# A change to a kernel

A Trainium2 kernel in raw Bass. Each change is traced through the code before it is run; then its result is given, and at the end why.

## The inputs

From the reference program:

~~~python
kernel_name = 'mk_vit_tower_cls_d1_tok_img256_r4_f965d7'
~~~

The reference program's inputs, by name, type and shape:

~~~text
x: float32 [32, 64, 64, 3]
cls_tok: float32 [1, 1, 64]
L0_tok_fc0_w: float32 [3, 32]
L0_tok_fc0_b: float32 [32]
L0_tok_sw0: float32 [32, 32, 20, 20]
L0_tok_cw0: float32 [32, 32]
L0_tok_cb0: float32 [32]
L0_tok_sw1: float32 [32, 32, 20, 20]
L0_tok_cw1: float32 [32, 32]
L0_tok_cb1: float32 [32]
L0_tok_sw2: float32 [32, 32, 20, 20]
L0_tok_cw2: float32 [32, 32]
L0_tok_cb2: float32 [32]
L0_tok_sw3: float32 [32, 32, 20, 20]
L0_tok_cw3: float32 [32, 32]
L0_tok_cb3: float32 [32]
L0_tok_fc1_w: float32 [32, 64]
L0_tok_fc1_b: float32 [64]
L0_tok_fc2_w: float32 [64, 1]
L0_tok_fc2_b: float32 [1]
L0_attn_w_qkv: float32 [64, 192]
L0_attn_b_qkv: float32 [192]
L0_attn_w_proj: float32 [64, 64]
L0_attn_b_proj: float32 [64]
L0_ffn_gate_w: float32 [64, 64]
L0_ffn_lattice_weights: float32 [64, 64, 64]
L0_ffn_out_w: float32 [64, 64]
L0_ffn_out_b: float32 [64]
L0_ffn_ln_g: float32 [64]
L0_ffn_ln_b: float32 [64]
~~~

## The kernel

This version passes the check below. Parts that the changes do not touch are left out, as marked.

~~~python
from contextlib import ExitStack
import concourse.bass as bass
from concourse import mybir
NIMG, GRID, CH, MODES, LAYERS = 32, 64, 32, 20, 4
FC = 64
RI = 2
B4 = 4
NG = 4
GIMG = B4 * NG
PASSES = NIMG // GIMG
PIX = GRID * GRID
BANK = 512
KYG = MODES // B4
KXD = MODES // B4
MIXB = KYG * KXD
KOUT = RI * MODES
Q = 32
OCT = 8
NOCT = GIMG // OCT
ROUNDS = GIMG // 2
SPW = KYG * KOUT
N_MIX = (MIXB + 3) // 4
SETS = 2
RING = 5
SLOT = [0, 1, 2, 3, 4]
LAST = MODES - B4
SPARE = 3
PIXELS_IN_INVERSE = [[], [], [], [2], [3], [0, 1], [4, 5], [6, 7, 8, 9, 10, 11]]
PIXELS_AFTER = [[], [12], [], [], [13], [], [], [14], [], [], [15], [], [], [], [], []]
PIXEL_ORDER = [k for slot in PIXELS_IN_INVERSE + PIXELS_AFTER for k in slot]
def head_pair(k):
    return (2, 4, 6)[k % 3]
def head_banks(p):
    return 2 if p == PASSES - 1 else 1
def pair_of(k):
    return (0, 4, 6)[(k - 2) % 3]
def columns_done(k):
    return max(k, 1)
def pixels_done(k):
    return max(PIXEL_ORDER.index(i) for i in range(k + 1)) + 1
FB = 4
EXPAND_AT = 4
BIAS = CH
DH0 = CH + 1
EH0 = DH0 + KOUT
TABLE = EH0 + 4 * Q
ROWN = 64
TOK = GRID + 1
HEADS, HD = 8, 8
EXPERTS, TOPK = 64, 6
RADIUS = 32
EH = EXPERTS // 2
EPS = 1e-5
NT = NIMG * TOK
BC = 4
NC = NIMG // BC
CT = BC * TOK
NZ = 5
ZT = NT // NZ
VH = HD + 1
LW = EXPERTS + 2
SENTINEL = -3.0e38
LB = 8
LK = NIMG // LB
PAIRS = EXPERTS // 2
OUTPUT_AT = [84, 104, 136]
PROJECT_AT = [n + 2 * i for n in OUTPUT_AT for i in range(LB // BC)]
ADD_AT = [n + 2 for n in PROJECT_AT]
CENTRE_AT = [n + 6 for n in OUTPUT_AT]
FINISH_AT = [n + 12 for n in OUTPUT_AT]
ZR = 6
LN_STEP = 13
ROWS_AT, CHOICE_AT, PARTS_AT = 26, 32, 40
TAIL_STEPS = 52
CHOICE_PAIRS = [None] + [[first + s * span // 12 for s in range(13)] for first, span in ((0, 12), (13, 14), (28, 12))]
# ... lines 76 to 87 left out
class Count:
    def __init__(self, sem, per_turn, unit=1, credit=0):
        self.sem, self.stride, self.unit, self.credit = sem, per_turn * unit, unit, credit
class Steps:
    def __init__(self, eng):
        self.eng, self.turn = eng, 0
    def wait(self, count, done):
        value = self.turn * count.stride + done * count.unit + count.credit
        if value > 0:
            self.eng.wait_ge(count.sem, value)
    def next(self):
        self.turn += 1
def vit_kernel(nc, coords_w, coords_c, expand0, fc0_t, tables, spec_w, fc1_w, fc1_b, fc2_w, fc2_b,
# ... lines 101 to 104 left out
    with ctx:
        def sb(name, shape, dt=F32):
            return ctx.enter_context(nc.sbuf_tensor(name, shape, dt))
        def sem(name):
            return ctx.enter_context(nc.semaphore(name))
        X = sb("X", [128, NG, B4, 4, 4, GRID])
        XC = sb("XC", [128, GIMG, 2, GRID])
        WORK = sb("WORK", [128, 2 * 5120])
        SPEC = sb("SPEC", [128, KYG, MODES, RI * GIMG])
        SW = sb("SW", [128, RING, B4, MODES * CH])
        MIXED = sb("MIXED", [128, MIXB * 128])
        S0 = sb("S0", [128, NOCT * SPW])
        work, spec_mem = WORK[:], SPEC[:].rearrange("p a b c -> p (a b c)")
        pieces = [SW[:, i] for i in range(RING)]
        XPS = sb("XPS", [128, SPARE * 1024])
        pixel_homes = ([work[:, 8192:9216], work[:, 9216:10240]] + [XPS[:, 1024 * i:1024 * i + 1024] for i in range(SPARE)]
                       + [MIXED[:, 1024 * i:1024 * i + 1024] for i in range(3)]
                       + [work[:, 1024 * i:1024 * i + 1024] for i in range(6)] + [XPS[:, 0:1024], XPS[:, 1024:2048]])
        XP = [home.rearrange("p (h u c v) -> p h u c v", h=2, c=CH, v=2) for home in pixel_homes]
        Z = [work[:, at:at + 1024].rearrange("p (y c v) -> p y c v", c=CH, v=2) for at in (8192, 9216, 6144, 7168)]
        COORDS = work[:, 8192:10240].rearrange("p (s h u c v) -> p s h u c v", s=NOCT, h=2, c=CH, v=2)
        ZC = work[:, 0:2048].rearrange("p (s y c v) -> p s y c v", s=NOCT, c=CH, v=2)
        G = work[:, 0:8192].rearrange("p (s b h o v) -> p s b h o v", s=2, b=B4, o=CH, v=2)
        MODE = [m.rearrange("p (y k o) -> p y k o", y=2, o=2 * CH)
                for m in (work[:, 8192:8192 + 2 * MODES * CH], spec_mem[:, 0:2 * MODES * CH])]
        FH = work[:, 4096:8192].rearrange("p (r n) -> p r n", n=BANK)
        HO = work[:, 8192:10240].rearrange("p (a b) -> p a b", a=4)
        DW = sb("DW", [128, 2, 2 * Q])
        EW = sb("EW", [128, 2 * GRID])
        ident = sb("ident", [128, 128])
        TABLES = sb("TABLES", [128, LAYERS, TABLE])
        E0 = sb("E0", [128, OCT, 128])
        F0 = sb("F0", [CH, OCT, Q])
        W0 = sb("W0", [128, OCT, CH])
        W1 = sb("W1", [128, FC])
        B1 = sb("B1", [128, 1])
        W2 = sb("W2", [128, CH])
        B2 = sb("B2", [128, 1])
        WQKVZ, WP = sb("WQKV", [128, 5 * GRID]), sb("WP", [GRID, GRID])
        WQKV = WQKVZ[0:GRID]
        BQK, BV, BP = sb("BQK", [128, 2]), sb("BV", [TOK, GRID]), sb("BP", [TOK, GRID])
        GATE, WO, OB = sb("GATE", [GRID, EXPERTS]), sb("WO", [128, GRID]), sb("OB", [TOK, GRID])
        LNG, LNB = sb("LNG", [TOK, GRID]), sb("LNB", [TOK, GRID])
        HM = sb("HM", [128, HEADS // 2])
        OUTSIDE = sb("OUTSIDE", [TOK, TOK])
        BAND4 = sb("BAND4", [TOK, 4 * TOK])
        T1 = work[:, 0:5120].rearrange("p (s a b) -> p s a b", s=2, a=KOUT)
        TR = work[:, 5120:10240].rearrange("p (r a b c) -> p r a b c", r=2, a=B4, b=MODES)
        PSALL = ctx.enter_context(nc.psum_tensor("PSALL", [128, 8, BANK], F32))
        PS = [PSALL[:, i, :] for i in range(8)]
        spec_bank, mix_bank = PS[2:4], PS[6:8]
        first_consts, consts = sem("columns_dft_loaded"), sem("consts_loaded")
        psum_zeroed, ring_zeroed = sem("psum_zeroed"), sem("weights_ring_zeroed")
        NF = GIMG * FB // 2
        xp_ready, c_full = Count(sem("pixels_on_partitions"), GIMG), Count(sem("columns_full"), columns_done(GIMG - 1))
# ... lines 160 to 165 stand in the diff
        stored = [Count(sem(f"modes_stored{g}"), 1, unit=16) for g in range(NG)]
        straight_in = Count(sem("first_modes_copied"), 1, unit=16 * (KXD + 1))
        pool_straight_in = Count(sem("first_modes_copied_by_pool"), 1, unit=16 * (KXD - 1))
        loaded = [None] + [Count(sem(f"modes_loaded{g}"), 1, unit=32) for g in range(1, NG)]
        ih_full, g_ready = Count(sem("inverse_rows_full"), 2 * NG), Count(sem("inverse_rows_ready"), 4 * NG, credit=4)
        x_full, x_ready = Count(sem("x_full"), 4 * NG, credit=16), Count(sem("x_ready"), 4 * NG, credit=16)
        c0_full, z0_ready = Count(sem("coords_columns_full"), 1), Count(sem("coords_rows_on_partitions"), NOCT)
        s0_full, s0_ready = Count(sem("coords_spectrum_full"), 1), Count(sem("coords_spectrum_ready"), 1)
        w0_full, w0_ready = Count(sem("fc0_pointwise_full"), 1), Count(sem("fc0_pointwise_ready"), 1)
        xw_in, xc_in = Count(sem("coords_pixels_loaded"), 1, unit=16), Count(sem("coords_loaded"), 1, unit=16)
        fc1_full, fc1_ready = Count(sem("fc1_full"), NF), Count(sem("fc1_ready"), NF)
        fc2_full, fc2_ready = Count(sem("fc2_full"), GIMG), Count(sem("fc2_ready"), GIMG)
        ho_out = Count(sem("hidden_stored"), NG, unit=128)
        arena = X[:].rearrange("p g b q c w -> p (g b q c w)")
        H = arena[0:TOK, 0:2048].rearrange("p (b d) -> p b d", b=NIMG)
        Y = arena[0:TOK, 2048:6144].rearrange("p (b t d) -> p b t d", b=NIMG, t=2)
        TMP = arena[0:TOK, 6144:8192].rearrange("p (b d) -> p b d", b=NIMG)
        YT = arena[:, 8192:8192 + NT]
        QTW = arena[:, 10272:10272 + NT + 128]
        QT = QTW[:, 0:NT]
        KT = arena[:, 12352:12352 + NT]
        V = T1[0:TOK, 0].rearrange("p a b -> p (a b)")[:, 0:NIMG * HEADS * VH].rearrange("p (b h e) -> p b h e", b=NIMG, h=HEADS)
        VZ = T1[:, 0].rearrange("p a b -> p (a b)")
        O = T1[0:TOK, 1].rearrange("p a b -> p (a b)")[:, 0:2048].rearrange("p (b d) -> p b d", b=NIMG)
        modes_mem = TR.rearrange("p r a b c -> p (r a b c)")
        sw_mem = SW[:].rearrange("p a b c -> p (a b c)")
        KM = sw_mem[:, 8320:8320 + HEADS * CT].rearrange("p (r h t) -> p r h t", r=2, h=HEADS // 2)
        HT = HEADS * TOK
        PR = sw_mem[0:TOK, 0:4 * HT].rearrange("p (r h t) -> p r h t", r=4, h=HEADS)
        PTZ = sw_mem[:, 4 * HT:6 * HT].rearrange("p (r h t) -> p r h t", r=2, h=HEADS)
        PT = PTZ[0:TOK]
        NV = TMP
        OT = MIXED[0:GRID, 0:2 * CT].rearrange("p (r t) -> p r t", r=2)
        LG = arena[0:TOK, 14272:14272 + NIMG * LW].rearrange("p (b e) -> p b e", b=NIMG)
        LR = MIXED[0:TOK, 640:640 + NIMG * LW].rearrange("p (b e) -> p b e", b=NIMG)
        SC = XC[0:TOK].rearrange("p b c w -> p (b c w)").rearrange("p (b e) -> p b e", b=NIMG)
        SC3 = [m.rearrange("p (b g t e) -> p b g t e", b=LB, g=2, t=3)
               for m in (arena[0:TOK, 10272:10272 + LB * 6 * EH], arena[0:TOK, 12352:12352 + LB * 6 * EH])]
        F = SC
        ZX = modes_mem[:, NT:NT + ZR * ZT].rearrange("p (r t) -> p r t", r=ZR)
        LT = modes_mem[:, 0:NT]
        PARTS3 = sw_mem[:, 0:NT].bitcast(BF16).rearrange("p (g t) -> p g t", g=2)
        REST = sw_mem[:, 6 * HT + 1024:6 * HT + 1024 + 2 * NT].rearrange("p (g t) -> p g t", g=2)
        WE = spec_mem[:, 0:EXPERTS // 2 * GRID].rearrange("p (e d) -> p e d", d=GRID)
        SEL = sw_mem[:, 6 * HT:6 * HT + 1024].bitcast(BF16).rearrange("p (e n) -> p e n", n=128)
        SQ = T1[0:TOK].rearrange("p s a b -> p (s a b)")[:, 0:NIMG * GRID].rearrange("p (b d) -> p b d", b=NIMG)
        M8 = spec_mem[0:TOK, 2560:2560 + NIMG * 8].rearrange("p (b e) -> p b e", b=NIMG)
        smx = sb("smx", [TOK, NIMG, HEADS])
        emx = sb("emx", [TOK, NIMG, HEADS])
        rden = sb("rden", [TOK, NIMG, HEADS])
        st = sb("st", [TOK, 4, NIMG])
        h_in, last_h_in, tail_w = sem("tokens_loaded"), sem("last_tokens_loaded"), sem("tail_weights_loaded")
        middle_h_in, wide_zeroed = sem("middle_tokens_loaded"), sem("qkv_rows_zeroed")
        hidden_tokens = hid_scr.rearrange("p g b (h w) -> h (p g b) w", w=GRID)
        probs_zeroed = sem("lower_probabilities_zeroed")
        we_in, sel_ready, zeros_set = sem("expert_weights_loaded"), sem("selector_ready"), sem("part_zeros_set")
        nv_full, nv_ready, em_ready, nw_ready = sem("outside_full"), sem("outside_ready"), sem("exp_max_ready"), sem("outside_weighed")
        ones_set = sem("ones_set")
        high_ready, rest_ready, mid_ready, lo_ready = sem("high_ready"), sem("rest_ready"), sem("middle_ready"), sem("low_ready")
        dve_step = sem("dve_step")
        var_ready, dev_ready = sem("variance_ready"), sem("deviation_ready")
        centred, squared, y_ready = sem("centred"), sem("squared"), sem("layernorm_ready")
        hb_ready, hl_ready, ob_ready = sem("residual_and_bias_ready"), sem("residual_and_shift_ready"), sem("output_bias_ready")
        sum_ready, mean_ready, square_sum_ready = sem("sums_ready"), sem("means_ready"), sem("square_sums_ready")
        inverse_ready, half_ready = sem("inverse_deviations_ready"), sem("first_half_normalized")
        top_ready, weight_ready = sem("top_scores_ready"), sem("score_weights_ready")
        chosen, weighed, ln_ready, scaled = sem("chosen"), sem("chosen_weighed"), sem("last_layernorm_ready"), sem("last_scaled")
        yt_full, yt_ready = sem("yt_full"), sem("yt_ready")
        q_full, q_ready = sem("q_full"), sem("q_ready")
        k_full, k_ready = sem("k_full"), sem("k_ready")
        v_full, v_ready = sem("v_full"), sem("v_ready")
        km_ready, s_full, s_ready = sem("masked_keys_ready"), sem("scores_full"), sem("scores_ready")
        max_ready, sub_ready, exp_ready = sem("max_ready"), sem("shifted_ready"), sem("exp_ready")
        pt_full, pt_ready = sem("pt_full"), sem("pt_ready")
        o_full, o_ready = sem("o_full"), sem("o_ready")
        ot_full, ot_ready = sem("ot_full"), sem("ot_ready")
        pj_full, pj_ready = sem("projected_full"), sem("projected_ready")
        lg_full, lg_ready = sem("logits_full"), sem("logits_ready")
        le_ready, lx_ready, sc_ready = sem("shifted_logits_ready"), sem("exp_logits_ready"), sem("expert_scores_ready")
        st_full = sem("st_full")
        gt_full, gt_ready = sem("gate_rows_full"), sem("gate_rows_ready")
        bc_full, zx_ready, zx_used = sem("broadcast_full"), sem("zx_ready"), sem("zx_used")
        lt_full, lt_ready = sem("lt_full"), sem("lt_ready")
        f_full, f_ready = sem("ffn_full"), sem("ffn_ready")
# ... lines 250 to 255 stand in the diff
                          MIXED[NG * x:128:2 * NG, d * MODES * CH:(d + 1) * MODES * CH]
                          ).then_inc(count.sem, 16)
        def tail_sync(sp):
            sp.dma_start(H[1:TOK, NIMG - B4:], hidden_tokens[:, NIMG - B4:]).then_inc(last_h_in, 16)
            sp.dma_start(WE, w_expert).then_inc(we_in, 16)
            for k in range(LK):
                a = slice(k * LB, (k + 1) * LB)
                if k < LK - 1:
                    sp.wait_ge(out_ready, k + 1)
                else:
                    sp.wait_ge(last_ready, 1)
                sp.dma_start(out.rearrange("b t d -> t b d")[:, a], TMP[:, a]).then_inc(out_stored, 16)
            sp.wait_ge(out_stored, 16 * LK)
        def tail_tensor(pe):
            pe.wait_ge(tail_w, 16 * TAIL_LOADS)
            pe.wait_ge(wide_zeroed, 1)
            def transposes(c, src, width, dst, full):
                for i in range(BC):
                    m = pe.transpose(dst[0:width, i * TOK:(i + 1) * TOK], src(c * BC + i), ident[0:TOK, 0:TOK])
                m.then_inc(full, 1)
            def qkv(c):
                pe.wait_ge(yt_ready, c + 1)
                x = YT[:, c * CT:(c + 1) * CT]
                if c:
                    pe.wait_ge(q_ready, c)
                pe.matmul(PS[2][:, 0:CT], WQKVZ[:, 0:2 * GRID], x, start=True, stop=True).then_inc(q_full, 1)
                if c:
                    pe.wait_ge(k_ready, c)
                pe.matmul(PS[3][:, 0:CT], WQKVZ[:, 2 * GRID:4 * GRID], x, start=True, stop=True).then_inc(k_full, 1)
                if c:
                    pe.wait_ge(v_ready, c)
                for i in range(BC):
                    b = c * BC + i
                    m = pe.matmul(PS[4][0:TOK, i * GRID:(i + 1) * GRID], YT[0:GRID, b * TOK:(b + 1) * TOK],
                                  WQKV[:, 4 * GRID:5 * GRID], start=True, stop=True)
                m.then_inc(v_full, 1)
            def outside_sums(c):
                pe.wait_ge(v_ready, c + 1)
                if c >= 2:
                    pe.wait_ge(nv_ready, c - 1)
                pe.matmul(PS[5 + c % 2][0:TOK, 0:BC * GRID].rearrange("p (b h e) -> p b h e", b=BC, h=HEADS), OUTSIDE[:],
                          V[:, c * BC:(c + 1) * BC, :, 0:HD], start=True, stop=True).then_inc(nv_full, 1)
            for i in range(6):
                pe.matmul(PS[7], ident[:], TABLES[:, :, 0:128], start=True, stop=True)
            for c in range(NC + 2):
                if c < NC:
                    pe.wait_ge(y_ready, c * BC // LB + 1)
                    if c >= 2:
                        pe.wait_ge(yt_ready, c - 1)
                    transposes(c, lambda b: Y[:, b, 0, :], GRID, PS[c % 2], yt_full)
# ... lines 306 to 356 left out
            def gate_rows(c):
                if c == 0:
                    pe.wait_ge(pj_ready, (ROWS_AT - 5) // BC)
                elif c == 1:
                    pe.wait_ge(pj_ready, (ROWS_AT - 5) // BC + 1)
                elif c == 2:
# ... lines 363 to 458 left out
        def tail_scalar(act):
            act.wait_ge(tail_w, 16 * TAIL_LOADS)
            def feature_rows(c, rows, done):
                act.wait_ge(yt_full, done + c + 1)
                nc.scalar.copy(YT[0:rows, c * CT:(c + 1) * CT], PS[c % 2][0:rows, 0:CT]).then_inc(yt_ready, 1)
# ... lines 464 to 495 left out
            def gate_rows_out(c):
                act.wait_ge(gt_full, c + 1)
                nc.scalar.copy(YT[:, c * CT:(c + 1) * CT], (PS[7] if c < 2 else PS[0])[:, 0:CT]).then_inc(gt_ready, 1)
            def gate_logits_out(c):
# ... lines 500 to 502 left out
                nc.scalar.copy(LG[:, c * BC:(c + 1) * BC, 0:EXPERTS],
                               (PS[7] if c < 2 else PS[1])[0:TOK, 0:BC * EXPERTS].rearrange("p (b e) -> p b e", b=BC)).then_inc(lg_ready, 1)
            def high_part(c):
                t = slice(c * CT, (c + 1) * CT)
                act.wait_ge(st_full, c + 1)
                nc.scalar.copy(PARTS3[0:3 * EH, :, t], PSALL[0:3 * EH, 6:8, 0:CT]).then_inc(high_ready, 1)
            def middle_part(c):
                t = slice(c * CT, (c + 1) * CT)
                act.wait_ge(rest_ready, c + 1)
                nc.scalar.copy(PARTS3[0:2 * EH, :, t], REST[0:2 * EH, :, t]).then_inc(mid_ready, 1)
            for i in range(TAIL_STEPS):
# ... lines 514 to 525 left out
                if i >= LAG and i - LAG < NIMG:
# ... lines 527 to 530 left out
                    nc.scalar.copy(PT[:, b % 2].rearrange("p (a h) t -> p a (h t)", a=2), PTP[0:TOK]).then_inc(pt_ready, 1)
# ... lines 532 to 546 left out
            for z in range(NZ):
# ... lines 548 to 557 left out
                nc.scalar.copy(LT[:, z * ZT:(z + 1) * ZT], PS[4 + z % 2][:, 0:ZT]).then_inc(lt_ready, 1)
            deviation(2, LK - 1)
        def outside_sums_out(act, c):
            act.wait_ge(nv_full, c + 1)
            nc.scalar.copy(NV[:, c * BC:(c + 1) * BC, :], PS[5 + c % 2][0:TOK, 0:BC * GRID].rearrange("p (b d) -> p b d", b=BC)
                           ).then_inc(nv_ready, 1)
        def turn_out(act, c):
            act.wait_ge(ot_full, c + 1)
            nc.scalar.copy(OT[:, c % 2, :], PS[7][0:GRID, 0:CT]).then_inc(ot_ready, 1)
# ... lines 567 to 672 left out
        def tail_vector(dve):
# ... lines 674 to 700 left out
            def in_head(m):
                if m in (9, 10):
                    if m == 9:
                        dve.wait_ge(fc1_full.sem, fc1_full.stride + GIMG)
# ... lines 705 to 870 left out
        def _(sp):
# ... lines 872 to 881 left out
            turn, passes = Steps(sp), Steps(sp)
# ... lines 883 to 897 left out
            def layer(p, l):
# ... lines 899 to 905 left out
                for n in range(1, NG):
                    sp.dma_start(spec_scr[n].rearrange("x j m -> j x m"),
                                 MIXED[n:128:NG].rearrange("j (x m) -> j x m", x=KXD)).then_inc(stored[n].sem, 16)
                for n in range(1, NG):
# ... lines 910 to 917 left out
            for p in range(PASSES):
                for l in range(LAYERS):
# ... lines 920 to 923 left out
                    turn.next()
                    if l + 1 < LAYERS or p + 1 < PASSES:
                        load_pieces((l + 1) % LAYERS)
                for n in range(NG):
                    if p == PASSES - 1 and n == 1:
                        sp.wait_ge(ho_out.sem, ho_out.stride)
                        sp.dma_start(H[0:1], cls_rows).then_inc(h_in, 16)
                        sp.dma_start(H[1:TOK, 0:GIMG], hidden_tokens[:, 0:GIMG]).then_inc(h_in, 16)
                    if p == PASSES - 1 and n == NG - 1:
                        sp.wait_ge(ho_out.sem, ho_out.stride + 128 * n)
                        sp.dma_start(H[1:TOK, GIMG:NIMG - B4], hidden_tokens[:, GIMG:NIMG - B4]).then_inc(middle_h_in, 16)
                    passes.wait(fc2_ready, B4 * (n + 1))
# ... lines 936 to 940 left out
                passes.next()
            sp.wait_ge(ho_out.sem, PASSES * NG * 128)
            tail_sync(sp)
        @block.tensor
        def _(pe):
# ... lines 946 to 948 left out
            pe.wait_ge(first_consts, 32)
            pe.wait_ge(consts, 16 * CONST_LOADS)
            turn, cols, passes, firsts = Steps(pe), Steps(pe), Steps(pe), Steps(pe)
            def dft_columns(banks, pixels):
                for i in range(2):
                    for h in range(2):
                        for j in range(2):
                            for p in range(4):
                                m = pe.matmul(banks[p][64 * j:64 * j + 64, 256 * i:256 * i + 256], DW[Q * p:Q * p + Q, h, :],
                                              pixels[i][Q * p:Q * p + Q, h, 4 * j:4 * j + 4].rearrange("p u c v -> p c u v"),
                                              start=(h == 0), stop=(h == 1), skip_group_check=True, tile_position=(Q * p, 64 * j))
                return m
            def two_columns():
                cols.wait(xp_ready, pixels_done(1))
                dft_columns(PS[4:8], XP[0:2]).then_inc(c_full.sem, 1)
            def columns(s):
                if s < GIMG:
                    cols.wait(xp_ready, pixels_done(s))
                    if s == 2:
                        turn.wait(x_ready, -1)
                    else:
                        cols.wait(z_ready, max(s - 2, 2))
                if s > 2:
                    cols.wait(half_full, s - 2)
                for h in range(2):
                    for j in range(2):
                        for image, p in ((s, 0), (s, 2), (s - 1, 1), (s - 1, 3)):
                            if 2 <= image < GIMG:
                                m = pe.matmul(PS[pair_of(image) + p // 2][64 * j:64 * j + 64, p % 2 * 256:p % 2 * 256 + 256],
                                              DW[Q * p:Q * p + Q, h, :],
                                              XP[image][Q * p:Q * p + Q, h, 4 * j:4 * j + 4].rearrange("p u c v -> p c u v"),
                                              start=(h == 0), stop=(h == 1), skip_group_check=True, tile_position=(Q * p, 64 * j))
                                if image == s:
                                    first = m
                if s < GIMG:
                    first.then_inc(half_full.sem, 1)
                if s > 2:
                    m.then_inc(c_full.sem, 1)
            def dft_rows(l, bank, at, z):
                for kyg in range(KYG):
                    for y in range(2):
                        m = pe.matmul(bank[64 * y:64 * y + 64, at + kyg * KOUT:at + kyg * KOUT + ROWN],
                                      z[:, 2 * kyg + y].rearrange("p c v -> p (c v)"), TABLES[:, l, DH0:DH0 + ROWN],
                                      start=True, stop=True, skip_group_check=True, tile_position=(0, 64 * y))
                return m
            def rows(l, k):
                r = k // 2
                cols.wait(z_ready, k + 1)
                if k % 2 == 0:
                    if r < 2:
# ... lines 999 to 1012 stand in the diff
            def first_pointwise(bank):
                for i in range(OCT):
                    for p in range(4):
                        m = pe.matmul(PS[bank][Q * p:Q * p + Q, i * CH:(i + 1) * CH], F0[:, i, :], TABLES[0:CH, 0, 0:CH],
                                      start=True, stop=True, tile_position=(0, Q * p))
                m.then_inc(w0_full.sem, 1)
            def first_rows(s, bank):
                firsts.wait(z0_ready, s + 1)
                m = dft_rows(0, PS[bank], s * SPW, ZC[:, s])
                if s == NOCT - 1:
                    m.then_inc(s0_full.sem, 1)
            def first_expand(r, banks):
                if r == 0:
                    firsts.wait(s0_ready, 1)
                    firsts.wait(w0_ready, 1)
                if banks is spec_bank:
                    if r >= 2:
                        turn.wait(sp_ready, r - 1)
                elif r:
                    turn.wait(sp_ready, r)
                for i in range(2 * r, 2 * r + 2):
                    m = pe.matmul(banks[r % 2][:, i % 2 * SPW:(i % 2 + 1) * SPW], E0[:, i % OCT, :],
                                  S0[:, i // OCT * SPW:(i // OCT + 1) * SPW], start=True, stop=True)
                m.then_inc(sp_full.sem, 1)
                if r == ROUNDS - 1:
                    firsts.next()
            def mix():
                for blk in range(MIXB):
                    kxd, kyg, job = blk // KYG, blk % KYG, blk // 4
                    if blk == 0:
                        turn.wait(sp_ready, ROUNDS)
                    if kyg == 0:
                        turn.wait(piece_in[SLOT[kxd]], SLOT[:kxd + 1].count(SLOT[kxd]))
                    if blk % 4 == 0 and job >= 2:
                        turn.wait(mix_ready, job - 1)
                    for q in range(B4):
                        c = (4 * kyg + q) * CH
                        m = pe.matmul(mix_bank[job % 2][32 * q:32 * q + RI * GIMG, (blk % 4) * 128:(blk % 4 + 1) * 128],
                                      SPEC[:, kyg, 4 * kxd + q, :], pieces[SLOT[kxd]][:, :, c:c + CH],
                                      start=True, stop=True, tile_position=(0, 32 * q))
                    if kyg == KYG - 1:
                        m.then_inc(piece_used.sem, 1)
                    if blk % 4 == 3 or blk == MIXB - 1:
                        if kyg == KYG - 1:
                            m = pe.matmul(mix_bank[job % 2][32 * q:32 * q + RI * GIMG, (blk % 4) * 128:(blk % 4 + 1) * 128],
                                          SPEC[:, kyg, 4 * kxd + q, :], pieces[SLOT[kxd]][:, :, c:c + CH],
                                          start=True, stop=True, tile_position=(0, 32 * q))
                        m.then_inc(mix_full.sem, 1)
            def inverse_rows(l, n, y):
                if n == 0 and y == 0:
# ... lines 1063 to 1065 left out
                elif y == 0:
# ... lines 1067 to 1069 left out
                for a, b in ((0, 8), (8, MODES // 2)):
# ... lines 1071 to 1077 left out
            def pointwise(l, n, t):
                for half in range(2):
                    if n or t:
                        turn.wait(x_ready, 2 * (2 * n + t) - 1 + half)
                    elif l == 0:
                        passes.wait(xc_in, 1)
# ... lines 1084 to 1125 left out
            def layer(p, l):
                if l:
                    forward(l)
                    cols.next()
# ... lines 1130 to 1133 left out
                for n in range(NG):
                    for t in range(SETS):
                        if n == NG - 1 and t and l < LAYERS - 1:
                            two_columns()
                        if n == NG - 1 and t and l == LAYERS - 1 and p + 1 < PASSES:
# ... lines 1139 to 1145 left out
                        if n + 1 < NG:
                            inverse_rows(l, n + 1, t)
            def head_first(p, tiles):
                for j in range(2):
                    for image, d in tiles:
                        if image < GIMG:
                            m = pe.matmul(PS[head_pair(2 * image + d // 2) + d % 2][FC * j:FC * (j + 1), :], W1[Q * d:Q * d + Q, :],
                                          X[Q * d:Q * d + Q, image // B4, image % B4, 2 * j:2 * j + 2].rearrange("p q c w -> p (q c w)"),
                                          start=True, stop=True, tile_position=(Q * d, FC * j))
                            if j and d % 2:
                                m.then_inc(fc1_full.sem, 1)
            first_columns_dft()
            first_pointwise(3)
            for s in range(NOCT):
                first_rows(s, 2)
            for r in range(ROUNDS):
                first_expand(r, spec_bank)
            for p in range(PASSES):
                layer(p, 0)
                turn.next()
                for l in range(1, LAYERS):
                    layer(p, l)
                    turn.next()
                turn.wait(x_ready, 0)
                turn.wait(g_ready, 0)
                head_first(p, [(0, 0), (0, 1)])
                for m0 in range(GIMG + 1):
                    if m0:
                        passes.wait(fc1_ready, 2 * m0)
                    if m0 < GIMG:
                        if m0 == 0 and p + 1 < PASSES:
                            firsts.wait(z0_ready, NOCT)
                        head_first(p, [(m0, 2), (m0 + 1, 0), (m0, 3), (m0 + 1, 1)])
                    if m0:
                        banks = head_banks(p)
                        if m0 > banks:
                            passes.wait(fc2_ready, m0 - banks)
                        for i in range(FB):
                            m = pe.matmul(PS[(m0 - 1) % banks][32 * i:32 * i + 32, :], W2[:], FH[:, (m0 - 1) % 2 * FB + i, :],
                                          start=True, stop=True, tile_position=(0, 32 * i))
                        m.then_inc(fc2_full.sem, 1)
                    if p + 1 < PASSES:
                        if m0 == 0:
                            first_pointwise(1)
                        if m0 in (1, 2):
                            if m0 == 1:
                                firsts.wait(w0_ready, 1)
                            first_rows(m0 - 1, 1)
                        if EXPAND_AT <= m0 < EXPAND_AT + ROUNDS:
                            first_expand(m0 - EXPAND_AT, [PS[1], PS[1]])
                passes.wait(fc2_ready, GIMG)
                passes.next()
            tail_tensor(pe)
# ... lines 1199 to 1211 stand in the diff
                    w = min(BANK, MIXB * 128 - j * BANK)
                    nc.scalar.copy(MIXED[:, j * BANK:j * BANK + w].rearrange("p (n o v) -> p n v o", o=CH, v=2),
                                   mix_bank[j % 2][:, 0:w].rearrange("p (n v o) -> p n v o", o=CH, v=2)).then_inc(mix_ready.sem, 1)
                turn.wait(mix_ready, N_MIX)
                if l == 0 and p:
                    act.wait_ge(ho_out.sem, p * ho_out.stride)
                straight(act, KXD - 1, 0, straight_in)
            def activated(l, n, t, p):
                turn.wait(x_full, 4 * n + 2 * t + p + 1)
                nc.scalar.activation(
                    X[:, n].rearrange("p b (z d) c w -> p d z b (c w)", z=2)[:, p, :, :, 2 * t * GRID:2 * (t + 1) * GRID],
                    PSALL[:, 2 * p:2 * p + 2, :].rearrange("p z (b n) -> p z b n", b=B4),
                    ACT.Gelu, bias=TABLES[:, l, BIAS:BIAS + 1]).then_inc(x_ready.sem, 1)
            def first_spectrum(bank):
                firsts.wait(s0_full, 1)
                nc.scalar.copy(S0[:], PS[bank][:, 0:NOCT * SPW]).then_inc(s0_ready.sem, 1)
# ... lines 1228 to 1235 stand in the diff
                        for d in range(2):
                            activated(l, n, t, d)
            first_spectrum(2)
            for r in range(ROUNDS):
                spectrum(r, spec_bank)
            for p in range(PASSES):
                for l in range(LAYERS):
                    layer(p, l)
                    turn.next()
                for m in range(GIMG):
                    for e in range(2):
                        k = 2 * m + e
                        passes.wait(fc1_full, k + 1)
                        if m >= 2 and e == 0:
                            passes.wait(fc2_full, m - 1)
                        s = k % 4 * 2
                        nc.scalar.activation(FH[:, s:s + 2, :], PSALL[:, head_pair(k):head_pair(k) + 2, :], ACT.Gelu, bias=B1[:, 0:1]
                                             ).then_inc(fc1_ready.sem, 1)
                    if p + 1 < PASSES:
                        if m == 2:
                            first_spectrum(1)
                        if EXPAND_AT <= m < EXPAND_AT + ROUNDS:
                            spectrum(m - EXPAND_AT, [PS[1], PS[1]])
                passes.next()
            tail_scalar(act)
        @block.vector
        def _(dve):
            for i in range(8):
                z = nc.vector.memset(PS[i], 0.0)
            z.then_inc(psum_zeroed, 1)
            dve.sem_inc(g_ready.sem, g_ready.credit)
            dve.wait_ge(first_consts, 32)
            turn, cols, passes, firsts = Steps(dve), Steps(dve), Steps(dve), Steps(dve)
            def pixels_onto_partitions(k):
                n, b = k // B4, k % B4
                if k < 12:
                    turn.wait(x_ready, 4 * (n + 1))
                    if k == 0:
                        turn.wait(ih_full, 6)
                    if k == 5:
                        turn.wait(straight_in, 1)
                        turn.wait(pool_straight_in, 1)
                        for g in range(1, NG):
                            turn.wait(stored[g], 1)
                    if k == 8:
                        turn.wait(x_full, 12)
                else:
                    turn.wait(x_ready, 4 * (n + 1) - 4 * NG)
                    if k == 12:
                        turn.wait(x_full, 0)
                    if k >= 14:
                        cols.wait(c_full, columns_done(k - 12))
                nc.vector.transpose(XP[k].rearrange("p h u c v -> p (h u) v c"),
                                    X[:, n, b].rearrange("p q c (h w) -> p h (q c) w", h=2)).then_inc(xp_ready.sem, 1)
            def rows_onto_partitions(z, bank, b):
                return nc.vector.transpose(
                    z.rearrange("p y c v -> p c y v"),
                    PSALL[:, bank:bank + 4, 256 * b:256 * b + 256].rearrange("p k (c g) -> p c k g", c=CH))
            def image_rows_onto_partitions(z, bank):
                return nc.vector.transpose(
                    z.rearrange("p y c v -> p c y v"),
                    PSALL[:, bank:bank + 2, :].rearrange("p b (k c g) -> p c (b k) g", k=2, c=CH))
            def first_rows_onto_partitions():
                firsts.wait(c0_full, 1)
                for s in range(NOCT):
                    rows_onto_partitions(ZC[:, s], 4, s).then_inc(z0_ready.sem, 1)
            def first_weights(bank):
                firsts.wait(w0_full, 1)
                nc.vector.tensor_copy(W0[:].rearrange("p a b -> p (a b)"), PS[bank][:, 0:OCT * CH]).then_inc(w0_ready.sem, 1)
                firsts.next()
            def inverse_rows_out(n, y, x):
                if x == 0:
                    turn.wait(ih_full, 2 * n + y + 1)
                    if n >= 2 and y == 0:
                        turn.wait(x_full, 4 * (n - 1))
                nc.vector.transpose(G[:, n % 2, 2 * x + y].rearrange("p h o v -> p o h v"),
                                    PSALL[:, 4 + 2 * x:6 + 2 * x, :].rearrange("p k (h o v) -> p (k h) o v", o=CH, v=2)
                                    .rearrange("p h o v -> p o h v")
                                    ).then_inc(g_ready.sem, 1)
            def layer(l):
                if l:
                    for k in range(GIMG):
                        cols.wait(c_full, columns_done(k))
                        if k < 2:
                            rows_onto_partitions(Z[k], 4, k).then_inc(z_ready.sem, 1)
                        else:
                            if k >= 4:
                                turn.wait(sp_full, (k - 4) // 2 + 1)
# ... lines 1324 to 1329 stand in the diff
                            inverse_rows_out(n, y, x)
                        if l + 1 < LAYERS:
                            for k in PIXELS_IN_INVERSE[2 * n + y]:
                                pixels_onto_partitions(k)
            in_head, tail = tail_vector(dve)
            first_rows_onto_partitions()
            first_weights(3)
            for p in range(PASSES):
                layer(0)
                turn.next()
                for l in range(1, LAYERS):
                    layer(l)
                    turn.next()
                    cols.next()
                if p + 1 < PASSES:
                    first_rows_onto_partitions()
                for m in range(GIMG):
                    if m % 4 == 0 and m:
                        passes.wait(ho_out, m // 4)
                    if m == 0 and p + 1 < PASSES:
                        first_weights(1)
                    if p == PASSES - 1:
                        in_head(m)
                    passes.wait(fc2_full, m + 1)
                    nc.vector.tensor_scalar(HO[:, m % 4, :], PS[m % head_banks(p)], B2[:, 0:1], None, ALU.add
                                            ).then_inc(fc2_ready.sem, 1)
                if p + 1 < PASSES:
                    passes.wait(ho_out, NG)
                passes.next()
            tail()
        @block.gpsimd
        def _(pool):
            nc.gpsimd.memset(WQKVZ[GRID:128], 0.0).then_inc(wide_zeroed, 1)
            pool.wait_ge(wide_zeroed, 1)
            nc.gpsimd.memset(SW[:], 0.0).then_inc(ring_zeroed, 1)
            pool.wait_ge(ring_zeroed, 1)
            for dst, src in [(WQKVZ[0:GRID], w_qkv), (BQK, b_qk), (BV, b_v), (WP, w_proj), (BP, b_proj), (GATE, gate_w),
                             (WO, out_w), (OB, out_b), (LNG, ln_g), (LNB, ln_b), (HM, head_mask),
                             (OUTSIDE, outside), (BAND4, band4)]:
                pool.dma_start(dst[:], src).then_inc(tail_w, 16)
            turn = Steps(pool)
            for p in range(PASSES):
                for l in range(LAYERS):
                    if l == 0 and p:
                        pool.wait_ge(ho_out.sem, p * ho_out.stride)
                    for d in range(KXD - 1):
                        turn.wait(mix_ready, -(-(d + 1) * KYG // 4))
                        straight(pool, d, 1, pool_straight_in)
                    turn.next()
            tail_pool(pool)
def row_of(layer, p, q, c):
    return 16 * p + 4 * q + c if layer % 2 else 4 * p + 16 * q + c
def constants():
    import numpy as np
    w = np.arange(GRID)
    k = np.arange(MODES)
# ... lines 1386 to 1388 left out
    dft_w = np.zeros((4, Q, 2, RI, Q))
    for h in range(2):
        dft_w[:, :, h, 0, 0:MODES], dft_w[:, :, h, 1, 0:MODES] = cos[Q * h:Q * h + Q], -sin[Q * h:Q * h + Q]
    dft_h = np.zeros((RI, GRID, MODES, RI))
    dft_h[0, :, :, 0], dft_h[1, :, :, 0] = cos, sin
    dft_h[0, :, :, 1], dft_h[1, :, :, 1] = -sin, cos
    idft_h = np.zeros((MODES, RI, GRID, RI))
# ... lines 1396 to 1398 left out
    idft_w = np.zeros((2, RI, Q, 2, GRID))
    for c in range(2):
        idft_w[c, 0, 0:MODES, c], idft_w[c, 1, 0:MODES, c] = twice * cos.T, -twice * sin.T
# ... lines 1402 to 1418 left out
def layout(inputs):
# ... lines 1420 to 1426 left out
    xc = xa.reshape(PASSES, GIMG, 4, 4, 4, SETS, 2, GRID)
    xa = xa.reshape(PASSES, NOCT, OCT, 4, 4, 4, 2, 2, 2, Q)
    d["coords_w"] = xa.transpose(0, 5, 9, 1, 8, 4, 6, 2, 3, 7).reshape(PASSES, 128, NOCT * 1024)
    d["coords_c"] = xc.transpose(0, 4, 3, 5, 2, 1, 6, 7).reshape(PASSES, 128, GIMG * 128)
# ... lines 1431 to 1447 left out
    d["spec_w"] = sw.transpose(0, 3, 6, 1, 5, 4, 2).reshape(LAYERS, KXD, B4, CH, MODES * CH)
# ... lines 1449 to 1469 left out
def program(nc, arrays):
    args = [nc.dram_tensor(f"in_{n}", arrays[n].shape, F32, kind="ExternalInput").ap() for n in INS]
    args.append(nc.dram_tensor("spec_scr", (NG, KXD, B4 * RI * B4, MODES * CH), F32).ap())
    args.append(nc.dram_tensor("hid_scr", (PASSES, NG, B4, PIX), F32).ap())
# ... lines 1474 to 1483 left out
~~~

## The check

Each version is built for the chip and then run in the instruction-level simulator with its race detector on. The run must end, and the outputs must be finite and agree with the reference within bounds. A version can fail by a data race, a semaphore race, a deadlock, NaN or inf, wrong values, a read of memory that it has not written, or a refusal by the build. The simulator fills memory that was never written with NaN and refuses most reads of bytes that still belong to an earlier tile.

## Change 1, to the kernel above

~~~diff
--- before.py
+++ after.py
@@ -160,6 +160,8 @@
         half_full = Count(sem("first_half_columns_full"), GIMG - 2)
         z_ready = Count(sem("rows_on_partitions"), GIMG)
         sp_full, sp_ready = Count(sem("sp_full"), ROUNDS), Count(sem("sp_ready"), ROUNDS)
+        late_full = Count(sem("next_to_last_image_full"), 1)
+        final_ready = Count(sem("last_image_spectrum_ready"), 1)
         mix_full, mix_ready = Count(sem("mix_full"), N_MIX), Count(sem("mix_ready"), N_MIX)
         piece_used = Count(sem("weights_piece_used"), KYG, credit=KYG - 1)
         piece_in = [Count(sem(f"weights_piece_loaded{i}"), SLOT.count(i), unit=64) for i in range(RING)]
@@ -250,6 +252,8 @@
         out_ready, last_ready, out_stored = sem("out_ready"), sem("last_chunk_ready"), sem("out_stored")
         SPR = [PSALL[:, 2 * i:2 * i + 2, 0:4 * TOK] for i in range(2)]
         PTP = PSALL[:, 4:6, 0:4 * TOK]
+        def last_image(y):
+            return SPEC[:].rearrange("p k m (r y x n) -> p n x y (k m) r", r=RI, x=2, n=NG)[:, NG - 1, 1, y]
         def straight(eng, d, x, count):
             at = 64 * x + RI * B4 * d
             eng.dma_start(MODE[0][at:at + RI * B4].rearrange("p y k o -> p y (k o)"),
@@ -999,14 +1003,21 @@
                         turn.wait(x_ready, 0)
                     else:
                         turn.wait(sp_ready, r - 1)
-                m = dft_rows(l, spec_bank[r % 2], k % 2 * SPW, Z[k % 4])
+                if k == GIMG - 1:
+                    turn.wait(sp_ready, r)
+                    m = dft_rows(l, spec_bank[0], 0, Z[k % 4])
+                else:
+                    m = dft_rows(l, spec_bank[r % 2], k % 2 * SPW, Z[k % 4])
                 if k % 2:
                     m.then_inc(sp_full.sem, 1)
+                elif k == GIMG - 2:
+                    m.then_inc(late_full.sem, 1)
             def forward(l):
                 for s in range(2, GIMG + 1):
                     columns(s)
                     rows(l, s - 2)
                 rows(l, GIMG - 1)
+                cols.wait(final_ready, 1)
             def first_columns_dft():
                 firsts.wait(xw_in, 1)
                 dft_columns(PS[4:8], [COORDS[:, i] for i in range(NOCT)]).then_inc(c0_full.sem, 1)
@@ -1199,13 +1210,16 @@
         @block.scalar
         def _(act):
             act.sem_inc(x_ready.sem, x_ready.credit)
-            turn, passes, firsts = Steps(act), Steps(act), Steps(act)
+            turn, cols, passes, firsts = Steps(act), Steps(act), Steps(act), Steps(act)
             def spectrum(r, banks):
                 turn.wait(sp_full, r + 1)
                 nc.scalar.copy(
                     SPEC[:].rearrange("p k m (r y x n) -> p n x y (k m) r", r=RI, x=2, n=NG)[:, r // 2, r % 2],
                     banks[r % 2][:, 0:2 * SPW].rearrange("p (b n r) -> p b n r", b=2, r=RI)
                 ).then_inc(sp_ready.sem, 1)
+            def last_spectrum():
+                cols.wait(late_full, 1)
+                nc.scalar.copy(last_image(0), spec_bank[1][:, 0:SPW].rearrange("p (n r) -> p n r", r=RI)).then_inc(sp_ready.sem, 1)
             def mixed(p, l):
                 for j in range(N_MIX):
                     turn.wait(mix_full, j + 1)
@@ -1228,8 +1242,10 @@
                 firsts.next()
             def layer(p, l):
                 if l:
-                    for r in range(ROUNDS):
+                    for r in range(ROUNDS - 1):
                         spectrum(r, spec_bank)
+                    last_spectrum()
+                    cols.next()
                 mixed(p, l)
                 for n in range(NG):
                     for t in range(SETS):
@@ -1324,6 +1340,9 @@
                             image_rows_onto_partitions(Z[k % 4], pair_of(k)).then_inc(z_ready.sem, 1)
                         for i in PIXELS_AFTER[k]:
                             pixels_onto_partitions(i)
+                    turn.wait(sp_full, ROUNDS)
+                    nc.vector.tensor_copy(last_image(1), spec_bank[0][:, 0:SPW].rearrange("p (n r) -> p n r", r=RI)
+                                          ).then_inc(final_ready.sem, 1)
                 for n in range(NG):
                     for y in range(2):
                         for x in range(2):
~~~

### Trace

1. The diff by hunk.
- Hunk 1 adds `late_full` and `final_ready`, each a Count of 1 per turn.
- Hunk 2 adds `last_image(y)`, a view of SPEC at n=3, x=1, y.
- Hunk 3 moves image 15's row transform to `spec_bank[0]` (PS[2]), columns 0:200, behind `turn.wait(sp_ready, r)`. It makes image 14 increment `late_full`, and it ends `forward` with `cols.wait(final_ready, 1)`.
- Hunk 4 gives ScalarE a `cols` Steps and `last_spectrum`, which reads PS[3] 0:200, writes SPEC and increments `sp_ready`.
- Hunk 5 cuts the ScalarE loop to 7 rounds, then calls `last_spectrum` and `cols.next()`.
- Hunk 6 adds a VectorE copy of PS[2] 0:200 into SPEC after the image loop, behind `sp_full` 8.

2. Do the Steps agree across engines? GIMG=16, ROUNDS=8, NG=4. TensorE runs `forward(l)` and then `cols.next()`, both under `if l:`. ScalarE calls `cols.next()` under `if l:`. VectorE calls it after `layer(l)` in `for l in range(1, LAYERS)`. With four layers and two passes, all three advance six times. First use: turn 0, so `late_full` ≥ 1 and `final_ready` ≥ 1. Middle, l=1 of pass 1: turn 3, so ≥ 4. Last, l=3 of pass 1: turn 5, so ≥ 6. Each layer with l>0 gives exactly one increment of each. The totals match.

3. Counts of the old semaphores. `sp_full` rises at odd k (1, 3, ..., 15), which is 8 per layer; the `elif` leaves image 14 out of it. `sp_ready` rises 7 times in `spectrum` and once in `last_spectrum`, so 8. Layer 0 still gets 8 from `first_expand` and `spectrum`. At l=1 of pass 0 the turn is 1: VectorE waits for `sp_full` ≥ 16, reached at k=15. ScalarE alone increments `sp_ready`, in its own order, so no other increment can stand in for a round.

4. Does image 14 overwrite unread PSUM? k=14 gives r=7, even, so `turn.wait(sp_ready, r - 1)` asks for 6: rounds 0 to 5 are copied. Round 5 was the last in PS[3] (5 % 2 = 1). PS[3] is free.

5. Does image 15 collide in PS[2]? Round 6 (images 12 and 13) sits in PS[2]. `turn.wait(sp_ready, r)` with r=7 asks for 7 increments, the seventh being `spectrum(6)`. Thus ScalarE has finished reading PS[2] before TensorE writes there. Meanwhile `last_spectrum` may read PS[3], a different bank. The Trainium skill on PSUM says two engines collide on the same bank and quadrant; different banks run clean. VectorE reads PS[2] only after `sp_full` 8, incremented by the last matmul of image 15, and matmuls complete in program order by the TensorE page. That pair of reads, PS[3] by ScalarE and PS[2] by VectorE, is also on separate banks.

6. Who touches PS[2] and PS[3] next? `mix` uses PS[6:8], and later inverse rows and pointwise follow it on the same queue. TensorE passes `final_ready` before leaving `forward`, so the VectorE read is over. `mix` at blk 0 does `turn.wait(sp_ready, ROUNDS)`, whose eighth increment is `last_spectrum`, so the PS[3] read is over before anything after that wait. The lines around the `mix` call (1130-1133) are left out, but nothing printed writes banks 2 or 3 between. `columns` only uses pairs starting at 0, 4 and 6.

7. Is the wait cycle free? VectorE finishes its loop at k=15 with `z_ready` raised, needing `sp_full` at most (15-4)//2+1 = 6. TensorE's k=15 needs `z_ready` 16 and `sp_ready` 7; the latter needs `sp_full` 7, given at k=13. ScalarE's `last_spectrum` needs `late_full`, given at k=14 before TensorE blocks. VectorE's new wait needs `sp_full` 8, given at k=15. TensorE then waits on VectorE's copy. Every wait looks to an earlier event. `PIXELS_AFTER[15]` is empty, so no pixel wait stands in the way.

8. Are the values placed correctly? SPEC's last axis has 32 entries as (r y x n) with sizes 2, 2, 2, 4, strides 16, 8, 4, 1. Old round 7 used n=7//2=3 and x=7%2=1, with y the image within the pair. `last_image(0)` addresses 7 and 23; `last_image(1)` addresses 15 and 31. The source of 200 columns is (n r) with n=100, r=2, matching (k m)=5·20 and r=2. The merge of k (stride 640) with m (stride 32, count 20) is exact. `dft_rows(..., 0, ...)` writes kyg·40 + 0:64; the last piece reaches 160+64=224, so each tail of 24 columns is overwritten by the next kyg and 200 hold image data. For image 14, `at` was 0 already. Image 15 formerly began at 200 and now begins at 0; its reader begins at 0 too.

9. Could ScalarE and VectorE race on SPEC? Image 14 covers entries 7 and 23, image 15 covers 15 and 31 of each 32. The bytes are disjoint although interleaved, so concurrent writes are not to the same memory.

10. Is the SPEC write ordered with older users? `MODE[1]` lies in `spec_mem[0:2560]`, and the earlier layer's inverse rows and mix read there on TensorE. The VectorE copy follows `sp_full` 8, raised by a later matmul on that queue. For this layer, `mix` follows `final_ready`, then `mix_full`, `mix_ready`, and the mode DMAs. Thus later loads into `spec_mem` are behind the copy. The exact load waits (910-917) are left out.

11. Does anything rely on `sp_ready` 8 meaning image 15 is done? `mix` does, but `final_ready` precedes it. VectorE's next writes into `work`, where Z[2] and Z[3] lie (6144, 7168), are G writes behind `ih_full`, raised after `mix`, hence after image 15's rows.

12. Legality. A VectorE fp32 copy from PSUM to SBUF has one tensor input and step patterns in the free dimensions; the skill permits it. The partition axis is dim 0 throughout. The ScalarE copy has the same form as before. Two more semaphores join roughly 120, under the 256 on the core, of which some are reserved. No buffer is added.

13. Forecast: no fault found. The riskiest new access is image 15's write into PS[2] while ScalarE was reading round 6; `turn.wait(sp_ready, r)` with r=7 closes it. The split SPEC completion is closed by `cols.wait(final_ready, 1)`. A clean run is expected, with residual doubt in unprinted lines.

Verdict before the run: it passes the check (chance of passing: 92 in 100).

### Result

The version passed the check. It also gave the right result on a Trainium2 chip.

## Why change 1 passed

A near version failed with a data race:

~~~text
PsumBankConflict: PSUM bank conflict (core 0): PE WRITE(PSALL) and the earlier Activation READ(PSALL) both use PSUM bank 3, partitions 0-31, and nothing orders them: the earlier instruction is Activation instruction #41 and engine PE is only synchronized with Activation instructions through #39.
Prior Instruction I-10903 : ACT TensorCopy wait:S[last_pair_first_image_full]>=1 out=[dt.float32@SPEC_set+7:[[3200, 128], [16, 200]]] in=[dt.float32@PSALL_set+1536:[[4096, 128], [1, 200]]] 
[cut]
~~~

From that version to this one (the hunks that bear on the fault; 3 others are left out):

~~~diff
--- before.py
+++ after.py
@@ -1005,9 +1004,13 @@
                     else:
                         turn.wait(sp_ready, r - 1)
-                m = dft_rows(l, spec_bank[r % 2], k % 2 * SPW, Z[k % 4])
+                if k == GIMG - 1:
+                    turn.wait(sp_ready, r)
+                    m = dft_rows(l, spec_bank[0], 0, Z[k % 4])
+                else:
+                    m = dft_rows(l, spec_bank[r % 2], k % 2 * SPW, Z[k % 4])
                 if k % 2:
                     m.then_inc(sp_full.sem, 1)
                 elif k == GIMG - 2:
-                    m.then_inc(first_full.sem, 1)
+                    m.then_inc(late_full.sem, 1)
             def forward(l):
                 for s in range(2, GIMG + 1):
@@ -1216,9 +1219,6 @@
                 ).then_inc(sp_ready.sem, 1)
             def last_spectrum():
-                cols.wait(first_full, 1)
-                nc.scalar.copy(last_image(0), PS[3][:, 0:SPW].rearrange("p (n r) -> p n r", r=RI))
-                turn.wait(sp_full, ROUNDS)
-                nc.scalar.copy(last_image(1)[:, FIRST_PART:], PS[3][:, SPW:2 * SPW].rearrange("p (n r) -> p n r", r=RI)[:, FIRST_PART:]
-                               ).then_inc(sp_ready.sem, 1)
+                cols.wait(late_full, 1)
+                nc.scalar.copy(last_image(0), spec_bank[1][:, 0:SPW].rearrange("p (n r) -> p n r", r=RI)).then_inc(sp_ready.sem, 1)
             def mixed(p, l):
                 for j in range(N_MIX):
@@ -1342,7 +1342,6 @@
                             pixels_onto_partitions(i)
                     turn.wait(sp_full, ROUNDS)
-                    nc.vector.tensor_copy(last_image(1)[:, 0:FIRST_PART],
-                                          PS[3][:, SPW:2 * SPW].rearrange("p (n r) -> p n r", r=RI)[:, 0:FIRST_PART]
-                                          ).then_inc(part_ready.sem, 1)
+                    nc.vector.tensor_copy(last_image(1), spec_bank[0][:, 0:SPW].rearrange("p (n r) -> p n r", r=RI)
+                                          ).then_inc(final_ready.sem, 1)
                 for n in range(NG):
                     for y in range(2):
~~~

The easiest place to break is the last image pair, where TensorE writes image 15 while ScalarE drains image 14. Image 14 lies in `PS[3]`, and `last_spectrum` may start as soon as `late_full` rises, before image 15 is written. The change sends image 15 to `spec_bank[0]`, which is `PS[2]`, with `m = dft_rows(l, spec_bank[0], 0, Z[k % 4])`. The line `turn.wait(sp_ready, r)`, with r=7, ensures that ScalarE has finished round 6 in that bank.

The near version kept image 15 in `PS[3]` at column 200. Its message names Activation instruction #41 reading `PSALL_set+1536`, that is 3·512, bank 3 columns 0 to 199, after `last_pair_first_image_full`. The PE write is likely image 15's. PE was synchronized with Activation only through #39, likely round 5, which the r-1=6 wait covers. Disjoint columns did not help.

The deciding rule stands in the message and in the Trainium skill's PSUM page: two engines on one bank and quadrant must be ordered, whatever the columns. On the reading side, VectorE waits for `sp_full`, and `cols.wait(final_ready, 1)` holds `mix` until its SPEC write is done.

The trace in hindsight. The forecast was right. Step 5 decided it: it put the ScalarE read in `PS[3]` and image 15 in `PS[2]`, and used the seventh `sp_ready` to free `PS[2]`. Step 10 is false in "`MODE[1]` lies in `spec_mem[0:2560]`": the slice is `0:2 * MODES * CH`, 2·20·32 = 1280; its ordering argument is unaffected. The counts in steps 2, 3, 7 and 8 recount correctly, and the message's offset +7 and step 16 over 200 agree with step 8's entries. Step 6 rested partly on the left-out lines around the `mix` call, and step 10 on the left-out load waits; the passing run raised no fault there, and the chip result was right.

To carry over. When a copy is split so that one engine drains part of a PSUM bank early, check whether the next matmul still writes that bank: disjoint columns need an ordering wait, and a move to another bank needs a wait for that bank's last reader.
